# Layer-0 edge weighting and per-group table copies moved from the vector engine to the scalar engine, with four working buffers folded into one allocation

A Trainium2 kernel in raw Bass, reviewed for correctness before it was run.

## The reference

~~~python
import numpy as np
import jax
import jax.numpy as jnp
def _softmax(x, axis=-1):
    return jax.nn.softmax(x, axis=axis)
def _gelu(x):
    return jax.nn.gelu(x, approximate=True)
def _silu(x):
    return jax.nn.silu(x)
def _sigmoid(x):
    return jax.nn.sigmoid(x)
def _layernorm(x, axis=-1, eps=1e-05):
    m = jnp.mean(x, axis=axis, keepdims=True)
    v = jnp.var(x, axis=axis, keepdims=True)
    return (x - m) / jnp.sqrt(v + eps)
def _scatter_add(tgt, idx, src, axis=0):
    return tgt.at[idx].add(src)
def _segment_sum(src, seg, n):
    return jax.ops.segment_sum(src, seg, n)
kernel_name = 'mk_gnn_preln_d2_gnn_r8_0fe3b5'
def setup_inputs(seed: int=0):
    np.random.seed(seed)
    _w = jnp.asarray
    def _rec_inputs():
        import jax
        import jax.numpy as jnp
        _gk = jax.random.key(seed)
        x = -0.0005121 + 1.001 * jax.random.normal(jax.random.fold_in(_gk, 1), (6250, 64), jnp.float32)
        src = jax.random.randint(jax.random.fold_in(_gk, 2), (200000,), 0, 6250, jnp.int32)
        dst = jnp.minimum((6250 * jax.random.uniform(jax.random.fold_in(_gk, 3), (200000,)) ** 2.0).astype(jnp.int32), 49999)
        _o = jnp.argsort(dst, stable=True)
        src = src[_o]
        dst = dst[_o]
        edge_attr_64 = -2.25437e-05 + 0.999858 * jax.random.normal(jax.random.fold_in(_gk, 12), (200000, 64), jnp.float32)
        edge_weight = jax.random.uniform(jax.random.fold_in(_gk, 13), (200000,), jnp.float32, 0.0, 1)
        return (x, src, dst, edge_attr_64, edge_weight)
    x, src, dst, edge_attr_64, edge_weight = _rec_inputs()
    def _L0_gnn_setup():
        import jax, jax.numpy as jnp
        import numpy as np
        N_NODES = 6250
        N_EDGES = 100000
        D_IN = 64
        D_OUT = 64
        key = jax.random.key(seed)
        k_x, k_src, k_dst, k_w, k_b = jax.random.split(key, 5)
        x = jax.random.normal(k_x, (N_NODES, D_IN), dtype=jnp.float32)
        edge_src = jax.random.randint(k_src, (N_EDGES,), 0, N_NODES, dtype=jnp.int64)
        edge_dst = jax.random.randint(k_dst, (N_EDGES,), 0, N_NODES, dtype=jnp.int64)
        edge_w = jnp.ones((N_EDGES,), dtype=jnp.float32)
        W = jax.random.normal(k_w, (D_IN, D_OUT), dtype=jnp.float32) * (1.0 / np.sqrt(D_IN))
        b = jax.random.normal(k_b, (D_OUT,), dtype=jnp.float32) * 0.01
        return {'x': x, 'edge_src': edge_src, 'edge_dst': edge_dst, 'edge_w': edge_w, 'W': W, 'b': b}
    _L0_gnn_all = _L0_gnn_setup()
    _L0_gnn_in = {k: v for k, v in _L0_gnn_all.items() if k in ('W', 'b')}
    del _L0_gnn_all
    def _L1_gnn_setup():
        import jax, jax.numpy as jnp
        import numpy as np
        N_NODES = 12500
        N_EDGES = 125000
        D_NODE = 64
        D_EDGE = 64
        key = jax.random.key(seed)
        ks = jax.random.split(key, 8)
        node_features = jax.random.normal(ks[0], (N_NODES, D_NODE), dtype=jnp.float32)
        edge_features = jax.random.normal(ks[1], (N_EDGES, D_EDGE), dtype=jnp.float32)
        src = jax.random.randint(ks[2], (N_EDGES,), 0, N_NODES)
        tgt = jax.random.randint(ks[3], (N_EDGES,), 0, N_NODES)
        fan_msg = D_NODE + D_EDGE
        W_msg = jax.random.uniform(ks[4], (fan_msg, D_NODE), dtype=jnp.float32, minval=-1.0 / np.sqrt(fan_msg), maxval=1.0 / np.sqrt(fan_msg))
        b_msg = jnp.zeros((D_NODE,), dtype=jnp.float32)
        W_upd = jax.random.uniform(ks[5], (D_NODE, D_NODE), dtype=jnp.float32, minval=-1.0 / np.sqrt(D_NODE), maxval=1.0 / np.sqrt(D_NODE))
        b_upd = jnp.zeros((D_NODE,), dtype=jnp.float32)
        eps = jnp.zeros((1,), dtype=jnp.float32)
        return {'node_features': node_features, 'edge_features': edge_features, 'W_msg': W_msg, 'b_msg': b_msg, 'W_upd': W_upd, 'b_upd': b_upd, 'eps': eps, 'src': src, 'tgt': tgt}
    _L1_gnn_all = _L1_gnn_setup()
    _L1_gnn_in = {k: v for k, v in _L1_gnn_all.items() if k in ('W_msg', 'b_msg', 'W_upd', 'b_upd', 'eps')}
    del _L1_gnn_all
    return {'x': x, 'src': src, 'dst': dst, 'edge_attr_64': edge_attr_64, 'edge_weight': edge_weight, 'L0_gnn_W': _L0_gnn_in['W'], 'L0_gnn_b': _L0_gnn_in['b'], 'L1_gnn_W_msg': _L1_gnn_in['W_msg'], 'L1_gnn_b_msg': _L1_gnn_in['b_msg'], 'L1_gnn_W_upd': _L1_gnn_in['W_upd'], 'L1_gnn_b_upd': _L1_gnn_in['b_upd'], 'L1_gnn_eps': _L1_gnn_in['eps']}
def reference(x, src, dst, edge_attr_64, edge_weight, L0_gnn_W, L0_gnn_b, L1_gnn_W_msg, L1_gnn_b_msg, L1_gnn_W_upd, L1_gnn_b_upd, L1_gnn_eps):
    import jax
    import jax.numpy as jnp
    def _L0_gnn_ref(x, edge_src, edge_dst, edge_w, W, b):
        import jax, jax.numpy as jnp
        import numpy as np
        N_NODES = 6250
        N_EDGES = 100000
        D_IN = 64
        D_OUT = 64
        h = x @ W + b
        msgs = edge_w[:, None] * h[edge_src]
        agg = jax.ops.segment_sum(msgs, edge_dst, num_segments=N_NODES)
        deg = jax.ops.segment_sum(edge_w, edge_dst, num_segments=N_NODES)
        agg = agg / (deg[:, None] + 1e-06)
        return jax.nn.relu(agg)
    def _L1_gnn_ref(node_features, edge_features, W_msg, b_msg, W_upd, b_upd, eps, src, tgt):
        import jax, jax.numpy as jnp
        import numpy as np
        N_NODES = 12500
        N_EDGES = 125000
        D_NODE = 64
        D_EDGE = 64
        src_feats = node_features[src]
        msg_in = jnp.concatenate([src_feats, edge_features], axis=-1)
        messages = jax.nn.gelu(msg_in @ W_msg + b_msg)
        agg = jax.ops.segment_sum(messages, tgt, num_segments=node_features.shape[0])
        h = (1.0 + eps) * node_features + agg
        out = jax.nn.gelu(h @ W_upd + b_upd)
        return out
    h = jnp.maximum(_layernorm(x, axis=-1), 0.0)
    x = x + _L0_gnn_ref(h, src, dst, edge_weight, L0_gnn_W, L0_gnn_b)
    h = jnp.maximum(_layernorm(x, axis=-1), 0.0)
    x = x + _L1_gnn_ref(h, edge_attr_64, L1_gnn_W_msg, L1_gnn_b_msg, L1_gnn_W_upd, L1_gnn_b_upd, L1_gnn_eps, src, dst)
    return x
_drawn_inputs = setup_inputs
def setup_inputs(seed=0):
    import zlib
    import numpy as np
    out = dict(_drawn_inputs(seed))
    spreads = {'L1_gnn_b_msg': (0.0, 0.1), 'L1_gnn_b_upd': (0.0, 0.382)}
    factors = {'edge_weight': 3.58, 'L0_gnn_b': 8.0}
    for name, (base, spread) in spreads.items():
        noise = np.random.default_rng([zlib.crc32(name.encode()), seed]).standard_normal(out[name].shape)
        drawn = base * np.exp(spread * noise) if base else spread * noise
        out[name] = jnp.asarray(drawn.astype(out[name].dtype))
    for name, factor in factors.items():
        out[name] = (out[name] * factor).astype(out[name].dtype)
    return out
~~~

## The kernel before

This version passed the check below.

Parts that the change does not touch are left out, as marked.

~~~python
import concourse.bass as bass
from concourse import mybir
from contextlib import ExitStack
def two_layer_gnn(
    nc: bass.Bass,
    x: bass.AP,
    src: bass.AP,
    dst: bass.AP,
    edge_attr: bass.AP,
    edge_weight: bass.AP,
    W0: bass.AP,
    b0: bass.AP,
    W_msg: bass.AP,
    b_msg: bass.AP,
    W_upd: bass.AP,
    b_upd: bass.AP,
    eps: bass.AP,
    out: bass.AP,
):
    fp32 = mybir.dt.float32
    i32 = mybir.dt.int32
    u16 = mybir.dt.uint16
# ... lines 23 to 25 left out
    ALU = mybir.AluOpType
    ACT = mybir.ActivationFunctionType
    AX = mybir.AxisListType
    N, D = x.shape
    E = src.shape[0]
    P = 128
    PN = 125
    KN = 5
    CHUNK = PN * KN
    NC = N // CHUNK
    assert NC * CHUNK == N
    J = 8
    G = P * J
    SLOTS = 4
    NG = -(-E // G)
    NG = -(-NG // SLOTS) * SLOTS
    BODIES = NG // SLOTS
    LAST = NG - 1
    assert (NG - 1) * G < E <= NG * G
    TWICE = NG * G - E
    assert TWICE % J == 0
    WIN = 128
    MAXW = -(-N // WIN)
    DA = D + 1
    HALF = (P, NG - P)
    LN_EPS = 1e-5
    DEG_EPS = 1e-6
    NK = NC * KN
    JG = J - 1
    EXTRA = 2
    JP = [[JG - (layer == 0 and s == EXTRA) for s in range(SLOTS)] for layer in range(2)]
    SPLIT = 3
    PAIRS = NG // 2
    PE2 = 2 * P
    PE3 = 3 * P
    h0_table = nc.dram_tensor("h0_table", (N, D), fp32, kind="Internal").ap()
    p1_table = nc.dram_tensor("p1_table", (N, D), fp32, kind="Internal").ap()
    last_src = nc.dram_tensor("last_src", (2, NG, P), u16, kind="Internal").ap()
# ... lines 64 to 67 left out
    UC = 2
    UNITS = NC // UC
    UN = UC * KN
    UQ = UN // 2
    UD = UN * D
    BANK = 512
    assert UC * UNITS == NC and UQ == 5
    CONSTS = 7
    ctx = ExitStack()
    with ctx:
        def sb(name, shape, dt=fp32):
            return ctx.enter_context(nc.sbuf_tensor(name, shape, dt))
        def sem(name):
            return ctx.enter_context(nc.semaphore(name))
# ... lines 82 to 106 left out
        src_last = sb("src_last", [P, 2, 2, P], u16)
        src_tab = sb("src_tab", [P, NG * J], u16)
        dw_tab = sb("dw_tab", [P, NG, 2, J])
        stat = sb("stat", [P, 2, 4])
        stat_i = sb("stat_i", [P, 2, 1], i32)
        row_f = sb("row_f", [1, 3, NG])
        minus_row = sb("minus_row", [1, NG])
        row_i = sb("row_i", [1, NG, 4], i32)
        base_bc = sb("base_bc", [P, NG])
        x_sb = sb("x_sb", [PN, NC, KN * D])
        h_sb = sb("h_sb", [PN, NC, KN * D])
        sq = sb("sq", [PN, 2, UC, KN * D])
        ln_m = sb("ln_m", [PN, 6, NK])
        deg = sb("deg", [PN, 2, UC, KN])
        sums_sb = sb("sums_sb", [DA, N + WIN])
        hT = sb("hT", [P, 2, UQ * PN])
        idx = sb("idx", [P, SLOTS, J], i32)
        rows = sb("rows", [P, SLOTS, J, DA])
        ea = sb("ea", [P, SLOTS, J * D])
        eT = sb("eT", [P, J // 2 * P])
        pre = sb("pre", [P, 2, J * D])
        msg = sb("msg", [P, 2, J * D])
        dw = sb("dw", [P, 2, 2, J])
        onehot = sb("onehot", [P, 2, J, WIN])
        tick = sb("tick", [1, SLOTS])
        ps = ctx.enter_context(nc.psum_tensor("ps", [P, 8, 512], fp32))
        psW = [ps[:, 0, 0:WIN], ps[:, 7, 0:WIN]]
        psT = ps[:, 1, :]
        psM = ps[:, 2, :]
        psR = [ps[:, 3:5, :], ps[:, 5:7, :]]
        psU = [ps[:, 1 + 2 * i:3 + 2 * i, :] for i in range(2)]
        psN = [ps[:, 1 + i, :] for i in range(2)]
        psH = ps[:, 5:7, :]
        psP = [ps[:, 0, :], ps[:, 7, :]]
        psS = ps[:, 7, :]
# ... lines 142 to 226 left out
        def _(sp):
# ... lines 228 to 233 left out
            def load_edges(to, a, loaded):
                sp.dma_start(to[:, 0, :], a[0:P * G].rearrange("(r e) -> r e", e=G)).then_inc(loaded, 16)
                sp.dma_start(to[0:HALF[1] - 1, 1, :],
                             a[P * G:LAST * G].rearrange("(r e) -> r e", e=G)).then_inc(loaded, 16)
                sp.dma_start(to[HALF[1] - 1:HALF[1], 1, :],
                             a[E - G:E].rearrange("(r e) -> r e", e=G)).then_inc(loaded, 16)
# ... lines 240 to 260 left out
            sp.dma_start(W0_sb[0:D, 0:D], W0).then_inc(s_w, 16)
            sp.dma_start(W0_sb[D:DA, 0:D], b0.rearrange("(a n) -> a n", a=1)).then_inc(s_w, 16)
            sp.dma_start(bm_bc[:, :], b_msg.rearrange("(a n) -> a n", a=1).to_broadcast([PN, D])).then_inc(s_w, 16)
            for h in range(2):
                sp.dma_start(W1a_sb[h * D:(h + 1) * D, h * D:(h + 1) * D], W_msg[0:D, :]).then_inc(s_w, 16)
                sp.dma_start(W1b_sb[h * D:(h + 1) * D, h * D:(h + 1) * D], W_msg[D:2 * D, :]).then_inc(s_w, 16)
            sp.dma_start(Wu_sb[0:D, :], W_upd).then_inc(s_w, 16)
            sp.dma_start(Wu_sb[D:DA, :], b_upd.rearrange("(a n) -> a n", a=1)).then_inc(s_w, 16)
            sp.dma_start(eps_sb[:, :], eps.rearrange("(a n) -> a n", a=1).to_broadcast([P, 1])).then_inc(s_w, 16)
            def load_ea(g, s):
# ... lines 271 to 275 left out
            def next_bc(layer, b, s):
                sp.wait_ge(s_pick[layer], 2 * b + (s // 2 + 2))
                load_bc(layer, 2 * b + (s // 2 + 3), (s // 2 + 1) % 2)
            sp.wait_ge(s_pick[0], 1)
            load_bc(0, 2, 0)
            with sp.Fori(0, BODIES - 2) as b:
                for s in (0, 2):
                    next_bc(0, b, s)
            next_bc(0, BODIES - 2, 0)
            sp.wait_ge(s_pick[0], PAIRS)
            for i in range(2):
                load_bc(1, i, i)
            sp.wait_ge(s_pick[1], 1)
            load_bc(1, 2, 0)
            for u in range(UNITS):
# ... lines 291 to 298 left out
            for s in range(SLOTS):
                sp.wait_ge(s_et, (BODIES - 2) * SLOTS + s + 1)
                load_ea((BODIES - 1) * SLOTS + s, s)
                if s == 0:
# ... lines 303 to 308 left out
        def _(pool):
            nc.gpsimd.memset(ident[:, :], 0.0).then_inc(s_identf, 1)
            pool.wait_ge(s_identf, 1)
            nc.gpsimd.affine_select(out=ident[:, :], in_=ident[:, :], compare_op=ALU.not_equal, fill=1.0,
                                    base=0, pattern=[[-1, P]], channel_multiplier=1).then_inc(s_const, 1)
            nc.gpsimd.iota(iota_i[:, :], pattern=[[1, WIN]], base=0, channel_multiplier=0).then_inc(s_const, 1)
            nc.gpsimd.memset(rows[:, :, :, D:DA], 1.0).then_inc(s_const, 1)
            nc.gpsimd.iota(node_i[:, :], pattern=[[1, 1]], base=0,
                           channel_multiplier=KN).then_inc(s_const, 1)
# ... lines 318 to 324 left out
            for layer, table in ((0, h0_table), (1, p1_table)):
                if layer == 1:
                    pool.wait_ge(s_agg, UNITS)
                    nc.gpsimd.memset(sums_sb[D:DA, :], 1.0).then_inc(s_ones, 1)
                pool.wait_ge(s_tabw[layer], UNITS * 16)
                with pool.Fori(layer * BODIES + 1, (layer + 1) * BODIES + 1) as turn:
                    for s in range(SLOTS):
                        pool.wait_ge(s_const, CONSTS)
                        pool.wait_ge(s_idx[s], turn)
                        pool.wait_ge(s_used[s], turn)
                        for j in range(JP[layer][s]):
                            nc.gpsimd.indirect_dma_start(
                                out=rows[:, s, j, 0:D], out_offset=None, in_=table[:, :],
                                in_offset=bass.IndirectOffsetOnAxis(ap=idx[:, s, j:j + 1].bitcast(u32), axis=0),
                            ).then_inc(s_gat[s], 16)
        @block.scalar
        def _(act):
            def copy_idx(g, s):
                nc.scalar.copy(idx[:, s, :], src_tab[:, bass.ds(g * J, J)]).then_inc(s_idx[s], 1)
            def square(layer, u):
                act.wait_ge(s_sub[layer], u + 1)
                if u >= 2:
                    act.wait_ge(s_var[layer], u - 1)
                nc.scalar.activation(sq[:, u % 2, :, :], unit(h_sb, u), ACT.Square).then_inc(s_sq[layer], 1)
            def root(layer, u):
                at = slice(u * UN, (u + 1) * UN)
                act.wait_ge(s_var[layer], u + 1)
                nc.scalar.activation(ln_m[:, 3, at], ln_m[:, 2, at], ACT.Sqrt).then_inc(s_std[layer], 1)
            def high(layer, u):
                nc.scalar.copy(split_to(u)[:, :, 0:D], rows3(unit(h_sb, u))).then_inc(s_hi[layer], 1)
            def middle(layer, u):
                act.wait_ge(s_rest[layer], u + 1)
                nc.scalar.copy(split_to(u)[:, :, D:2 * D], rows3(sq[:, u % 2, :, :])).then_inc(s_mid[layer], 1)
            def take(first, to, done):
                for half in range(2):
                    r = HALF[half]
                    act.wait_ge(s_tr, first + half + 1)
                    for m in range(2):
                        last = nc.scalar.copy(
                            to[:, 4 * m:4 * m + 4, half * P:half * P + r],
                            psR[half][:, m, :].rearrange("p (j g) -> p j g", g=P)[:, :, 0:r])
                    last.then_inc(done, 1)
            for u in range(UNITS + 1):
                if u < UNITS:
                    square(0, u)
                if u:
                    root(0, u - 1)
            act.wait_ge(s_src, 48)
            nc.scalar.copy(src_last[:, 0, :, :], src_raw[:, 0, :].rearrange("r (p j) -> r j p", j=J)[:, JG - 1:J, :])
            nc.scalar.copy(src_last[0:HALF[1], 1, :, :],
                           src_raw[0:HALF[1], 1, :].rearrange("r (p j) -> r j p", j=J)[:, JG - 1:J, :]).then_inc(s_last, 1)
            take(0, src_tab[:, :].rearrange("p (g j) -> p j g", j=J), s_srct)
            act.wait_ge(s_srct, 2)
            for s in range(SLOTS):
                copy_idx(s, s)
            act.wait_ge(s_h[0], UNITS)
            for u in range(UNITS):
                high(0, u)
            take(2, dw_tab[:, :, 0, :].rearrange("p g j -> p j g"), s_dwt)
            for u in range(UNITS):
                middle(0, u)
            take(4, dw_tab[:, :, 1, :].rearrange("p g j -> p j g"), s_dwt)
            with act.Fori(0, BODIES - 1) as b:
                for s in range(SLOTS):
                    act.wait_ge(s_gat[s], (b + 1) * (16 * JP[0][s]))
                    copy_idx((b + 1) * SLOTS + s, s)
            for s in range(SLOTS):
                act.wait_ge(s_gat[s], BODIES * 16 * JP[0][s])
                copy_idx(s, s)
            act.wait_ge(s_scale, 1)
            for u in range(UNITS + 2):
                if u >= 2:
                    v = u - 2
                    act.wait_ge(s_ht, v + 1)
                    if v >= 2:
                        act.wait_ge(s_tab, v - 1)
                        act.wait_ge(s_seed[0], v - 1)
                    nc.scalar.copy(hT[:, v % 2, 0:4 * PN], psH[:, 0, 0:4 * PN])
                    nc.scalar.copy(hT[:, v % 2, 4 * PN:5 * PN], psH[:, 1, 0:PN]).then_inc(s_htc, 1)
                if u < UNITS:
                    square(1, u)
                if 1 <= u <= UNITS:
                    root(1, u - 1)
                if u >= 2:
                    act.wait_ge(s_htc, v + 1)
                    for q in range(UQ):
                        last = nc.scalar.activation(nodes_of(v * UN + 2 * q + 1), hT[D:P, v % 2, q * PN:(q + 1) * PN],
                                                    ACT.Copy, scale=scale1[D:P, 0:1])
                    last.then_inc(s_seed[1], 1)
            act.wait_ge(s_picked[0], NG)
            for u in range(UNITS):
                act.wait_ge(s_tabc, u + 1)
                high(1, u)
                if u:
                    middle(1, u - 1)
            middle(1, UNITS - 1)
            def message(b, s):
                act.wait_ge(s_et, b * SLOTS + (s + 1))
                nc.scalar.copy(eT[:, :], psT[:, :]).then_inc(s_etc, 1)
                act.wait_ge(s_used[s], b + (1 + BODIES + 1))
                act.wait_ge(s_done, b * SLOTS + (s + 1))
                nc.scalar.activation(msg[:, s % 2, :], pre[:, s % 2, :], ACT.Gelu_apprx_tanh).then_inc(s_msg, 1)
            with act.Fori(0, BODIES - 1) as b:
                for s in range(SLOTS):
                    message(b, s)
                    copy_idx((b + 1) * SLOTS + s, s)
            for s in range(SLOTS):
                message(BODIES - 1, s)
            for c in range(NC):
                act.wait_ge(s_fin_mm, c + 1)
                nc.scalar.activation(h_sb[:, c, :], psN[c % 2][0:PN, 0:KN * D], ACT.Gelu_apprx_tanh).then_inc(s_fin_g, 1)
        @block.tensor
        def _(pe):
            pe.wait_ge(s_const, CONSTS)
            def turn(a, half, to):
                r = HALF[half]
                v = a[0:r, half, :].rearrange("r (p j) -> r j p", j=J)
                for j in range(J):
                    last = nc.tensor.transpose(to[:, j // 4, (j % 4) * P:(j % 4) * P + r],
                                               v[:, j, :], ident[0:r, 0:r])
                last.then_inc(s_tr, 1)
# ... lines 446 to 461 left out
            nc.tensor.matmul(psS[:, 0:NG], ones_row[:, :], row_f[:, 0, :],
                             start=True, stop=True).then_inc(s_base_ps, 1)
            pe.wait_ge(s_wt, 48)
            for half in range(2):
                pe.wait_ge(s_dwt, half + 1)
                turn(w_raw, half, psR[half])
            def gather(layer, b, s, shift):
                g = b * SLOTS + (s + shift)
                pair = 2 * b + (s + shift) // 2
                at = (s + shift) % 2 * P
                pe.wait_ge(s_pick[layer], pair + 1)
                if shift:
                    pe.wait_ge(s_prow[layer], g)
                for n in range(NK):
                    last = nc.tensor.matmul(psG[(s + shift) % 2], pick[(s + shift) // 2 % 2][0:PN, n, at:at + P],
                                            parts[:, n, :], start=(n == 0), stop=(n == NK - 1))
                last.then_inc(s_picked[layer], 1)
            def extra(q):
# ... lines 480 to 482 left out
                return last
            def next_extra(b, s, last_body):
                if s == 0:
                    extra(2)
                elif s == 1:
                    extra(3).then_inc(s_xpicked, 1)
                elif s == 2 and not last_body:
                    pe.wait_ge(s_half, b + 1)
                    pe.wait_ge(s_xrow, b + 1)
                    extra(0)
                elif s == 3 and not last_body:
                    extra(1).then_inc(s_xused, 1)
            def windows(layer, b, s, lhs, width):
                g = b * SLOTS + s
                pe.wait_ge(s_oh[layer], b * SLOTS + (s + 1))
                pe.wait_ge(s_acc[layer], b * SLOTS + (s + 1))
                def product(done):
                    for j in range(J):
                        last = nc.tensor.matmul(psW[s % 2][0:width, :], lhs(j), onehot[:, s % 2, j, :],
                                                start=(j == 0), stop=(j == J - 1))
                    last.then_inc(done[layer], 1)
                product(s_win)
                count = pe.value_load(row_i[0:1, bass.ds(g, 1), 1], min_val=1, max_val=MAXW)
                with pe.If(count > 1):
                    before = pe.value_load(row_i[0:1, bass.ds(g, 1), 2], min_val=0, max_val=MAXW * NG)
                    with pe.Fori(0, count - 1) as i:
                        pe.wait_ge(s_more_oh[layer], before + i + 1)
                        product(s_more_win)
            pe.wait_ge(s_parts[0], UNITS)
            pe.wait_ge(s_dwt, 4)
            gather(0, 0, 0, 0)
            extra(0)
            extra(1).then_inc(s_xused, 1)
            pe.wait_ge(s_tables, 1)
            def first(b, last_body):
                for s in range(SLOTS):
                    if not (last_body and s == SLOTS - 1):
                        gather(0, b, s, 1)
                    next_extra(b, s, last_body)
                    pe.wait_ge(s_gat[s], (b + 1) * (16 * JP[0][s]))
                    pe.wait_ge(s_prow[0], b * SLOTS + (s + 2))
                    if s == EXTRA:
                        pe.wait_ge(s_xrow, b + 1)
                    windows(0, b, s, lambda j, s=s: rows[:, s, j, :], DA)
            with pe.Fori(0, BODIES - 1) as b:
                first(b, False)
            first(BODIES - 1, True)
            for s in range(SLOTS):
                pe.wait_ge(s_used[s], BODIES + 1)
            pe.wait_ge(s_acc[0], NG + 2)
            pe.wait_ge(s_w, 16 * 10)
            def sums_product(sums, c, W, width, to):
                v = sums[:, c * CHUNK:(c + 1) * CHUNK].rearrange("f (p k) -> f k p", k=KN)
                for k in range(KN):
                    last = nc.tensor.matmul(to[0:PN, k * width:(k + 1) * width], v[:, k, :], W,
                                            start=True, stop=True)
                return last
            for u in range(UNITS + 2):
                if u < UNITS:
                    if u >= 2:
                        pe.wait_ge(s_x1, u - 1)
                    for i in range(UC):
                        last = sums_product(sums_sb, u * UC + i, W0_sb[:, :], DA, psU[u % 2][:, i, :])
                    last.then_inc(s_agg, 1)
                if u >= 2:
# ... lines 548 to 551 left out
                    flat = unit(h_sb, v).rearrange("p c e -> p (c e)")
                    for q in range(UQ):
                        last = nc.tensor.transpose(psH[:, q // 4, q % 4 * PN:(q % 4 + 1) * PN],
                                                   flat[:, q * P:(q + 1) * P], ident[0:PN, 0:PN])
# ... lines 556 to 563 left out
                    last.then_inc(s_tab, 1)
            def edge_transpose(b, s, shift):
                slot = (s + shift) % SLOTS
                g = b * SLOTS + (s + shift)
                pe.wait_ge(s_ea[slot], (b + (s + shift) // SLOTS + 1) * 16)
                if shift:
                    pe.wait_ge(s_etc, g)
# ... lines 571 to 573 left out
                last.then_inc(s_et, 1)
            def edge_product(b, s, shift):
                g = b * SLOTS + (s + shift)
                pe.wait_ge(s_etc, g + 1)
                if shift:
                    pe.wait_ge(s_used[s], b + (1 + BODIES + 1))
                for q in range(J // 2):
                    last = nc.tensor.matmul(psM[:, q * P:(q + 1) * P], eT[:, q * P:(q + 1) * P],
                                            W1b_sb[:, :], start=True, stop=True)
                last.then_inc(s_em, 1)
            pe.wait_ge(s_tabc, UNITS)
# ... lines 585 to 587 left out
            edge_product(0, 0, 0)
            def second(b, last_body):
                for s in range(SLOTS):
                    if not (last_body and s == SLOTS - 1):
                        edge_transpose(b, s, 1)
                        gather(1, b, s, 1)
                        edge_product(b, s, 1)
                    pe.wait_ge(s_msg, b * SLOTS + (s + 1 + 2))
                    windows(1, b, s, lambda j, s=s: msg[:, s % 2, j * D:(j + 1) * D], D)
            with pe.Fori(0, BODIES - 1) as b:
                second(b, False)
            second(BODIES - 1, True)
            pe.wait_ge(s_done, NG + 2)
            pe.wait_ge(s_ones, 1)
            pe.wait_ge(s_acc[1], NG + 2)
            for c in range(NC):
                if c >= 2:
                    pe.wait_ge(s_fin_g, c - 1)
                sums_product(sums_sb, c, Wu_sb[:, :], D, psN[c % 2]).then_inc(s_fin_mm, 1)
        @block.vector
        def _(dve):
            at = [0, 0]
            def meta(ins):
                at[0] += 1
                ins.then_inc(s_dvm, 1)
# ... lines 613 to 619 left out
            step(nc.vector.memset(W0_sb[:, :], 0.0))
            nc.vector.memset(W0_sb[D:DA, D:DA], 1.0)
            nc.vector.memset(ones_row[:, :], 1.0).then_inc(s_const, 1)
            def m(q, u):
# ... lines 624 to 631 left out
            def variance(layer, u):
                dve.wait_ge(s_sq[layer], u + 1)
                step(nc.vector.tensor_reduce(m(4, u), rows3(sq[:, u % 2, :, :]), AX.X, ALU.add))
                nc.vector.tensor_scalar(m(2, u), m(4, u), 1.0 / D, LN_EPS,
                                        ALU.mult, ALU.add).then_inc(s_var[layer], 1)
            def normed(layer, u):
                dve.wait_ge(s_std[layer], u + 1)
                step(nc.vector.reciprocal(m(5, u), m(3, u)))
                nc.vector.scalar_tensor_tensor(out=rows3(unit(h_sb, u)), in0=rows3(unit(h_sb, u)), scalar=0.0,
                                               in1=mb(5, u), op0=ALU.max, op1=ALU.mult).then_inc(s_h[layer], 1)
            def rest(layer, u):
                dve.wait_ge(s_hi[layer], u + 1)
# ... lines 644 to 664 left out
            for half in range(2):
# ... lines 666 to 668 left out
                meta(nc.vector.tensor_tensor(stat[0:r, half, 2:3], stat[0:r, half, 1:2], stat[0:r, half, 0:1],
                                             ALU.subtract))
                meta(nc.vector.tensor_copy(stat_i[0:r, half, :], stat[0:r, half, 2:3]))
                meta(nc.vector.tensor_scalar(stat_i[0:r, half, :], stat_i[0:r, half, :], 7, None,
                                             ALU.logical_shift_right))
                last = nc.vector.tensor_scalar_add(stat[0:r, half, 3:4], stat_i[0:r, half, :], 1.0)
            last.then_inc(s_stats, 1)
            dve.wait_ge(s_stat_t, 1)
            meta(nc.vector.tensor_copy(row_f[:, 0:2, :],
                                       psS[0:1, :].rearrange("a (q g) -> a q g", q=2)[:, :, 0:NG]))
            nc.vector.tensor_tensor_scan(row_f[:, 2, :], row_f[:, 1, :], minus_row[:, :], 0.0,
                                         ALU.add, ALU.add).then_inc(s_rowf, 1)
            dve.wait_ge(s_rowf, 1)
            meta(nc.vector.scalar_tensor_tensor(out=row_f[:, 2, :], in0=row_f[:, 2, :], scalar=1.0,
                                                in1=row_f[:, 1, :], op0=ALU.add, op1=ALU.subtract))
            meta(nc.vector.tensor_copy(row_i[:, :, 0:3].rearrange("a g q -> a q g"), row_f[:, :, :]))
            rest(0, 0)
            rest(0, 1)
            dve.wait_ge(s_base_ps, 1)
            meta(nc.vector.tensor_copy(base_bc[:, :], psS[:, 0:NG]))
            dve.wait_ge(s_dwt, 2)
            meta(nc.vector.tensor_tensor(dw_tab[:, :, 0, :], dw_tab[:, :, 0, :],
                                         base_bc[:, :].unsqueeze(2).to_broadcast([P, NG, J]), ALU.subtract))
            meta(nc.vector.memset(dw_tab[0:TWICE // J, LAST, 0, :], -1e6))
            def onehots(layer, par, done):
                for j in range(J):
                    if layer == 0:
                        last = nc.vector.tensor_scalar(onehot[:, par, j, :], iota[:, :], dw[:, par, 0, j:j + 1],
                                                       dw[:, par, 1, j:j + 1], ALU.is_equal, ALU.mult)
                    else:
                        last = nc.vector.tensor_scalar(onehot[:, par, j, :], iota[:, :], dw[:, par, 0, j:j + 1],
                                                       None, ALU.is_equal)
                last.then_inc(done, 1)
            def first_onehots(layer, b, s, shift):
                g = b * SLOTS + (s + shift)
                par = (s + shift) % 2
                nc.vector.tensor_copy(dw[:, par, :, :], dw_tab[:, bass.ds(g, 1), :, :].rearrange(
                    "p a q j -> p (a q) j")).then_inc(s_dw[layer], 1)
                dve.wait_ge(s_dw[layer], b * SLOTS + (s + shift + 1))
                onehots(layer, par, s_oh[layer])
            def width(layer, i):
                return PE3 if layer == 0 and i == 0 else PE2
            def offsets(layer, i, turn, q):
                w = width(layer, i)
                dve.wait_ge(s_bc[layer][i], turn * (32 if w == PE3 else 16))
                nc.vector.tensor_scalar(src_off[:, 0:w], src_bc[:, i, 0:w], node_f[:, 0:1], None,
                                        ALU.subtract).then_inc(s_off[layer], 1)
                dve.wait_ge(s_off[layer], q + 1)
            def pick_half(layer, i, half):
                w = width(layer, i)
                for n in range(half * NK // 2, (half + 1) * NK // 2):
                    last = nc.vector.tensor_scalar(pick[i][0:PN, n, 0:w], src_off[:, 0:w],
                                                   float(n // KN * CHUNK + n % KN), None, ALU.is_equal)
                if half == 1:
                    last.then_inc(s_pick[layer], 1)
                return last
            def next_pick(layer, b, s):
                if s % 2:
                    dve.wait_ge(s_picked[layer], b * SLOTS + (s + 1))
                    if layer == 0 and s == 1:
                        dve.wait_ge(s_xused, b + 1)
                    offsets(layer, (s + 3) // 2 % 2, b + ((s + 3) // 4 + 1), 2 * b + (s + 3) // 2)
                    last = pick_half(layer, (s + 3) // 2 % 2, 0)
                    if layer == 0 and s == 1:
                        last.then_inc(s_half, 1)
                else:
                    pick_half(layer, (s // 2 + 1) % 2, 1)
            def first_pick(layer):
                offsets(layer, 0, 1, 0)
                pick_half(layer, 0, 0)
                pick_half(layer, 0, 1)
            def second_pick(layer):
                dve.wait_ge(s_pick[layer], 1)
                offsets(layer, 1, 1, 1)
                pick_half(layer, 1, 0)
            def picked_rows(layer, b, s, shift):
                slot = (s + shift) % SLOTS
                dve.wait_ge(s_picked[layer], b * SLOTS + (s + shift + 1))
                nc.vector.tensor_reduce(rows[:, slot, JG, 0:D], psG[slot % 2].rearrange("p (q d) -> p d q", q=SPLIT),
                                        AX.X, ALU.add).then_inc(s_prow[layer], 1)
            def extra_rows(b):
                dve.wait_ge(s_xpicked, b + 1)
                nc.vector.tensor_reduce(rows[:, EXTRA, JG - 1, 0:D], psX.rearrange("p (q d) -> p d q", q=SPLIT),
                                        AX.X, ALU.add).then_inc(s_xrow, 1)
            def windows_of(b, s):
                g = b * SLOTS + s
                base = dve.value_load(row_i[0:1, bass.ds(g, 1), 0], min_val=0, max_val=N - 1)
                count = dve.value_load(row_i[0:1, bass.ds(g, 1), 1], min_val=1, max_val=MAXW)
                return base, count
            def sums(layer, b, s, width, base, count):
                g = b * SLOTS + s
                par = s % 2
                dve.wait_ge(s_win[layer], b * SLOTS + (s + 1))
                dve.wait_ge(s_acc[layer], b * SLOTS + (s + 2))
                to = sums_sb[0:width, bass.ds(base, WIN)]
                nc.vector.tensor_tensor(to, to, psW[par][0:width, :], ALU.add).then_inc(s_acc[layer], 1)
                with dve.If(count > 1):
                    before = dve.value_load(row_i[0:1, bass.ds(g, 1), 2], min_val=0, max_val=MAXW * NG)
                    dve.wait_ge(s_acc[layer], b * SLOTS + (s + 3))
                    dve.sem_inc(s_passed, 1)
                    with dve.Fori(0, count - 1) as i:
                        k = before + i + 1
                        nc.vector.tensor_scalar_add(dw[:, par, 0, :], dw[:, par, 0, :],
                                                    -float(WIN)).then_inc(s_more_dw[layer], 1)
                        dve.wait_ge(s_more_dw[layer], k)
                        onehots(layer, par, s_more_oh[layer])
                        dve.wait_ge(s_more_win[layer], k)
                        at_node = nc.s_assert_within(base + i * WIN + WIN, 0, N - 1, skip_runtime_bounds_check_because=(
                            "a group has just enough windows to reach its greatest target, which is below N"))
                        to = sums_sb[0:width, bass.ds(at_node, WIN)]
                        nc.vector.tensor_tensor(to, to, psW[par][0:width, :], ALU.add).then_inc(s_more_acc[layer], 1)
                        dve.wait_ge(s_more_acc[layer], k)
                nc.vector.memset(tick[:, s:s + 1], 0.0).then_inc(s_used[s] if layer == 0 else s_done, 1)
            for u in range(UNITS):
                low(0, u)
                if u + 2 < UNITS:
                    rest(0, u + 2)
            dve.wait_ge(s_tr, 6)
            first_pick(0)
            dve.wait_ge(s_dwt, 4)
            nc.vector.memset(tick[:, :], 0.0).then_inc(s_tables, 1)
            dve.wait_ge(s_zero, 1)
            first_onehots(0, 0, 0, 0)
            second_pick(0)
            picked_rows(0, 0, 0, 0)
            def first(b, last_body):
                for s in range(SLOTS):
                    if not (last_body and s == SLOTS - 1):
                        first_onehots(0, b, s, 1)
                    if not last_body or s == 0:
                        next_pick(0, b, s)
                    if last_body and s == 1:
                        dve.wait_ge(s_picked[0], NG - 2)
                        dve.wait_ge(s_xpicked, BODIES)
                        first_pick(1)
                    base, count = windows_of(b, s)
                    if not (last_body and s == SLOTS - 1):
                        picked_rows(0, b, s, 1)
                        if s == 1:
                            extra_rows(b)
                    else:
                        dve.wait_ge(s_picked[0], NG)
                        second_pick(1)
                    sums(0, b, s, DA, base, count)
            with dve.Fori(0, BODIES - 1) as b:
                first(b, False)
            first(BODIES - 1, True)
            def residual(u):
                dve.wait_ge(s_agg, u + 1)
                agg = psU[u % 2][0:PN, :, 0:KN * DA].rearrange("p c (k f) -> p c k f", f=DA)
                xu = unit(x_sb, u).rearrange("p c (k d) -> p c k d", d=D)
                hu = unit(h_sb, u).rearrange("p c (k d) -> p c k d", d=D)
                step(nc.vector.tensor_scalar_add(deg[:, 0, :, :], agg[:, :, :, D], DEG_EPS))
                step(nc.vector.reciprocal(deg[:, 1, :, :], deg[:, 0, :, :]))
                step(nc.vector.tensor_tensor(hu, agg[:, :, :, 0:D],
                                             deg[:, 1, :, :].unsqueeze(3).to_broadcast([PN, UC, KN, D]), ALU.mult))
                nc.vector.scalar_tensor_tensor(out=xu, in0=hu, scalar=0.0, in1=xu,
                                               op0=ALU.max, op1=ALU.add).then_inc(s_x1, 1)
# ... lines 827 to 860 left out
            for u in range(UNITS):
                if u + 1 < UNITS:
                    rest(1, u + 1)
                low(1, u)
            def message_sum(b, s, shift):
                slot = (s + shift) % SLOTS
                g = b * SLOTS + (s + shift)
                dve.wait_ge(s_em, g + 1)
                dve.wait_ge(s_gat[slot], BODIES * 16 * JP[0][slot] + (b + (s + shift) // SLOTS + 1) * (16 * JG))
                dve.wait_ge(s_prow[1], g + 2)
                dve.wait_ge(s_msg, g + 1)
                nc.vector.tensor_tensor(pre[:, slot % 2, :].rearrange("p (j d) -> p j d", d=D),
                                        psM.rearrange("p (j d) -> p j d", d=D), rows[:, slot, :, 0:D],
                                        ALU.add).then_inc(s_used[slot], 1)
            first_onehots(1, 0, 0, 0)
            picked_rows(1, 0, 0, 0)
            message_sum(0, 0, 0)
            def second(b, last_body):
                for s in range(SLOTS):
                    if not (last_body and s == SLOTS - 1):
# ... lines 881 to 894 left out
_INS = ["x", "src", "dst", "edge_attr_64", "edge_weight", "L0_gnn_W", "L0_gnn_b", "L1_gnn_W_msg",
        "L1_gnn_b_msg", "L1_gnn_W_upd", "L1_gnn_b_upd", "L1_gnn_eps"]
_OUTS = [((6250, 64), "float32")]
def kernel(**inputs):
# ... lines 899 to 904 left out
    for name in _INS:
        a = _np.ascontiguousarray(inputs[name])
        arrays[f"in_{name}_dram"] = a
        args.append(nc.dram_tensor(f"in_{name}_dram", a.shape, _mybir.dt.from_np(a.dtype), kind="ExternalInput").ap())
    for i, (shape, dtype) in enumerate(_OUTS):
        dt = _mybir.dt.from_np(_np.dtype(dtype))
        args.append(nc.dram_tensor(f"out_{i}_dram", shape, dt, kind="ExternalOutput").ap())
# ... lines 912 to 916 left out
~~~

## The change

The vector engine limits the layer-0 edge loop, so the edge weight is taken out of the one-hot build. The scalar engine now scales each gathered row by its weight into `wrows`, which the tensor engine multiplies by a plain 0/1 one-hot. The scalar engine also copies each group's targets and weights into a four-slot `dw`, two groups ahead, for both layers. To make room, `pre`, `msg`, `wrows` and `hT` become views of one buffer, `room`, and `s_used` and `s_done` are recounted to match.

~~~diff
--- before.py
+++ after.py
@@ -118,16 +118,18 @@
         sq = sb("sq", [PN, 2, UC, KN * D])
         ln_m = sb("ln_m", [PN, 6, NK])
         deg = sb("deg", [PN, 2, UC, KN])
         sums_sb = sb("sums_sb", [DA, N + WIN])
-        hT = sb("hT", [P, 2, UQ * PN])
         idx = sb("idx", [P, SLOTS, J], i32)
         rows = sb("rows", [P, SLOTS, J, DA])
         ea = sb("ea", [P, SLOTS, J * D])
         eT = sb("eT", [P, J // 2 * P])
-        pre = sb("pre", [P, 2, J * D])
-        msg = sb("msg", [P, 2, J * D])
-        dw = sb("dw", [P, 2, 2, J])
+        room = sb("room", [P, 4 * J * D])
+        pre = room[:, 0:2 * J * D].rearrange("p (i e) -> p i e", i=2)
+        msg = room[:, 2 * J * D:].rearrange("p (i e) -> p i e", i=2)
+        wrows = room[:, 0:2 * J * DA].rearrange("p (i j f) -> p i j f", i=2, j=J)
+        hT = room[:, 0:2 * UQ * PN].rearrange("p (i e) -> p i e", i=2)
+        dw = sb("dw", [P, SLOTS, 2, J])
         onehot = sb("onehot", [P, 2, J, WIN])
         tick = sb("tick", [1, SLOTS])
         ps = ctx.enter_context(nc.psum_tensor("ps", [P, 8, 512], fp32))
         psW = [ps[:, 0, 0:WIN], ps[:, 7, 0:WIN]]
@@ -338,8 +340,11 @@
                                 in_offset=bass.IndirectOffsetOnAxis(ap=idx[:, s, j:j + 1].bitcast(u32), axis=0),
                             ).then_inc(s_gat[s], 16)
         @block.scalar
         def _(act):
+            def copy_dw(layer, g, slot):
+                nc.scalar.copy(dw[:, slot, :, :].rearrange("p q j -> p (q j)"),
+                               dw_tab[:, bass.ds(g, 1), :, :].rearrange("p a q j -> p (a q j)")).then_inc(s_dw[layer], 1)
             def copy_idx(g, s):
                 nc.scalar.copy(idx[:, s, :], src_tab[:, bass.ds(g * J, J)]).then_inc(s_idx[s], 1)
             def square(layer, u):
                 act.wait_ge(s_sub[layer], u + 1)
@@ -383,15 +388,36 @@
             take(2, dw_tab[:, :, 0, :].rearrange("p g j -> p j g"), s_dwt)
             for u in range(UNITS):
                 middle(0, u)
             take(4, dw_tab[:, :, 1, :].rearrange("p g j -> p j g"), s_dwt)
+            act.wait_ge(s_tables, 1)
+            act.wait_ge(s_dwt, 4)
+            for s in range(2):
+                copy_dw(0, s, s)
+            def first(b, last_body):
+                for s in range(SLOTS):
+                    g = b * SLOTS + s
+                    act.wait_ge(s_gat[s], (b + 1) * (16 * JP[0][s]))
+                    if last_body:
+                        copy_idx(s, s)
+                    else:
+                        copy_idx((b + 1) * SLOTS + s, s)
+                    act.wait_ge(s_done, g + 1)
+                    if last_body and s >= 2:
+                        copy_dw(1, s - 2, s - 2)
+                    else:
+                        copy_dw(0, g + 2, (s + 2) % SLOTS)
+                    act.wait_ge(s_dw[0], g + 1)
+                    act.wait_ge(s_prow[0], g + 2)
+                    if s == EXTRA:
+                        act.wait_ge(s_xrow, b + 1)
+                    for j in range(J):
+                        last = nc.scalar.activation(wrows[:, s % 2, j, :], rows[:, s, j, :], ACT.Copy,
+                                                    scale=dw[:, s, 1, j:j + 1])
+                    last.then_inc(s_used[s], 1)
             with act.Fori(0, BODIES - 1) as b:
-                for s in range(SLOTS):
-                    act.wait_ge(s_gat[s], (b + 1) * (16 * JP[0][s]))
-                    copy_idx((b + 1) * SLOTS + s, s)
-            for s in range(SLOTS):
-                act.wait_ge(s_gat[s], BODIES * 16 * JP[0][s])
-                copy_idx(s, s)
+                first(b, False)
+            first(BODIES - 1, True)
             act.wait_ge(s_scale, 1)
             for u in range(UNITS + 2):
                 if u >= 2:
                     v = u - 2
@@ -421,16 +447,19 @@
             def message(b, s):
                 act.wait_ge(s_et, b * SLOTS + (s + 1))
                 nc.scalar.copy(eT[:, :], psT[:, :]).then_inc(s_etc, 1)
                 act.wait_ge(s_used[s], b + (1 + BODIES + 1))
-                act.wait_ge(s_done, b * SLOTS + (s + 1))
+                act.wait_ge(s_done, b * SLOTS + (NG + s + 1))
                 nc.scalar.activation(msg[:, s % 2, :], pre[:, s % 2, :], ACT.Gelu_apprx_tanh).then_inc(s_msg, 1)
             with act.Fori(0, BODIES - 1) as b:
                 for s in range(SLOTS):
                     message(b, s)
+                    copy_dw(1, b * SLOTS + (s + 2), (s + 2) % SLOTS)
                     copy_idx((b + 1) * SLOTS + s, s)
             for s in range(SLOTS):
                 message(BODIES - 1, s)
+                if s < 2:
+                    copy_dw(1, NG - SLOTS + s + 2, s + 2)
             for c in range(NC):
                 act.wait_ge(s_fin_mm, c + 1)
                 nc.scalar.activation(h_sb[:, c, :], psN[c % 2][0:PN, 0:KN * D], ACT.Gelu_apprx_tanh).then_inc(s_fin_g, 1)
         @block.tensor
@@ -518,18 +547,14 @@
                 for s in range(SLOTS):
                     if not (last_body and s == SLOTS - 1):
                         gather(0, b, s, 1)
                     next_extra(b, s, last_body)
-                    pe.wait_ge(s_gat[s], (b + 1) * (16 * JP[0][s]))
-                    pe.wait_ge(s_prow[0], b * SLOTS + (s + 2))
-                    if s == EXTRA:
-                        pe.wait_ge(s_xrow, b + 1)
-                    windows(0, b, s, lambda j, s=s: rows[:, s, j, :], DA)
+                    pe.wait_ge(s_used[s], b + 2)
+                    windows(0, b, s, lambda j, s=s: wrows[:, s % 2, j, :], DA)
             with pe.Fori(0, BODIES - 1) as b:
                 first(b, False)
             first(BODIES - 1, True)
-            for s in range(SLOTS):
-                pe.wait_ge(s_used[s], BODIES + 1)
+            pe.wait_ge(s_done, NG + 2)
             pe.wait_ge(s_acc[0], NG + 2)
             pe.wait_ge(s_w, 16 * 10)
             def sums_product(sums, c, W, width, to):
                 v = sums[:, c * CHUNK:(c + 1) * CHUNK].rearrange("f (p k) -> f k p", k=KN)
@@ -596,9 +621,9 @@
                     windows(1, b, s, lambda j, s=s: msg[:, s % 2, j * D:(j + 1) * D], D)
             with pe.Fori(0, BODIES - 1) as b:
                 second(b, False)
             second(BODIES - 1, True)
-            pe.wait_ge(s_done, NG + 2)
+            pe.wait_ge(s_done, 2 * NG + 2)
             pe.wait_ge(s_ones, 1)
             pe.wait_ge(s_acc[1], NG + 2)
             for c in range(NC):
                 if c >= 2:
@@ -688,25 +713,17 @@
             meta(nc.vector.tensor_copy(base_bc[:, :], psS[:, 0:NG]))
             dve.wait_ge(s_dwt, 2)
             meta(nc.vector.tensor_tensor(dw_tab[:, :, 0, :], dw_tab[:, :, 0, :],
                                          base_bc[:, :].unsqueeze(2).to_broadcast([P, NG, J]), ALU.subtract))
-            meta(nc.vector.memset(dw_tab[0:TWICE // J, LAST, 0, :], -1e6))
-            def onehots(layer, par, done):
+            nc.vector.memset(dw_tab[0:TWICE // J, LAST, 0, :], -1e6).then_inc(s_tables, 1)
+            def onehots(slot, done):
                 for j in range(J):
-                    if layer == 0:
-                        last = nc.vector.tensor_scalar(onehot[:, par, j, :], iota[:, :], dw[:, par, 0, j:j + 1],
-                                                       dw[:, par, 1, j:j + 1], ALU.is_equal, ALU.mult)
-                    else:
-                        last = nc.vector.tensor_scalar(onehot[:, par, j, :], iota[:, :], dw[:, par, 0, j:j + 1],
-                                                       None, ALU.is_equal)
+                    last = nc.vector.tensor_scalar(onehot[:, slot % 2, j, :], iota[:, :], dw[:, slot, 0, j:j + 1],
+                                                   None, ALU.is_equal)
                 last.then_inc(done, 1)
             def first_onehots(layer, b, s, shift):
-                g = b * SLOTS + (s + shift)
-                par = (s + shift) % 2
-                nc.vector.tensor_copy(dw[:, par, :, :], dw_tab[:, bass.ds(g, 1), :, :].rearrange(
-                    "p a q j -> p (a q) j")).then_inc(s_dw[layer], 1)
                 dve.wait_ge(s_dw[layer], b * SLOTS + (s + shift + 1))
-                onehots(layer, par, s_oh[layer])
+                onehots((s + shift) % SLOTS, s_oh[layer])
             def width(layer, i):
                 return PE3 if layer == 0 and i == 0 else PE2
             def offsets(layer, i, turn, q):
                 w = width(layer, i)
@@ -724,8 +741,9 @@
                 return last
             def next_pick(layer, b, s):
                 if s % 2:
                     dve.wait_ge(s_picked[layer], b * SLOTS + (s + 1))
+                    dve.wait_ge(s_pick[layer], 2 * b + (s + 3) // 2)
                     if layer == 0 and s == 1:
                         dve.wait_ge(s_xused, b + 1)
                     offsets(layer, (s + 3) // 2 % 2, b + ((s + 3) // 4 + 1), 2 * b + (s + 3) // 2)
                     last = pick_half(layer, (s + 3) // 2 % 2, 0)
@@ -767,27 +785,25 @@
                     dve.wait_ge(s_acc[layer], b * SLOTS + (s + 3))
                     dve.sem_inc(s_passed, 1)
                     with dve.Fori(0, count - 1) as i:
                         k = before + i + 1
-                        nc.vector.tensor_scalar_add(dw[:, par, 0, :], dw[:, par, 0, :],
+                        nc.vector.tensor_scalar_add(dw[:, s, 0, :], dw[:, s, 0, :],
                                                     -float(WIN)).then_inc(s_more_dw[layer], 1)
                         dve.wait_ge(s_more_dw[layer], k)
-                        onehots(layer, par, s_more_oh[layer])
+                        onehots(s, s_more_oh[layer])
                         dve.wait_ge(s_more_win[layer], k)
                         at_node = nc.s_assert_within(base + i * WIN + WIN, 0, N - 1, skip_runtime_bounds_check_because=(
                             "a group has just enough windows to reach its greatest target, which is below N"))
                         to = sums_sb[0:width, bass.ds(at_node, WIN)]
                         nc.vector.tensor_tensor(to, to, psW[par][0:width, :], ALU.add).then_inc(s_more_acc[layer], 1)
                         dve.wait_ge(s_more_acc[layer], k)
-                nc.vector.memset(tick[:, s:s + 1], 0.0).then_inc(s_used[s] if layer == 0 else s_done, 1)
+                nc.vector.memset(tick[:, s:s + 1], 0.0).then_inc(s_done, 1)
             for u in range(UNITS):
                 low(0, u)
                 if u + 2 < UNITS:
                     rest(0, u + 2)
             dve.wait_ge(s_tr, 6)
             first_pick(0)
-            dve.wait_ge(s_dwt, 4)
-            nc.vector.memset(tick[:, :], 0.0).then_inc(s_tables, 1)
             dve.wait_ge(s_zero, 1)
             first_onehots(0, 0, 0, 0)
             second_pick(0)
             picked_rows(0, 0, 0, 0)
@@ -799,8 +815,9 @@
                         next_pick(0, b, s)
                     if last_body and s == 1:
                         dve.wait_ge(s_picked[0], NG - 2)
                         dve.wait_ge(s_xpicked, BODIES)
+                        dve.wait_ge(s_pick[0], PAIRS)
                         first_pick(1)
                     base, count = windows_of(b, s)
                     if not (last_body and s == SLOTS - 1):
                         picked_rows(0, b, s, 1)
~~~

## The check

The check is the build for the chip, then a run in the instruction-level simulator with its race detector on. The run must end, and the outputs must be finite and agree with the reference within bounds. The ways it can end:

A. it passes
B. a data race: two accesses to the same memory (SBUF, PSUM or DRAM) that nothing orders, a PSUM bank conflict among them
C. a semaphore race: a wait that different increments can meet, or an increment or clear that is not ordered with a wait and can change what the wait sees
D. deadlock or hang: instructions wait on each other for ever, whether the build finds the cycle, the simulator stops, or the run times out
E. NaN or inf turns up in an output or on the way
F. wrong values: finite, but they differ from the reference by more than the check allows
G. a read of memory that was never written or still holds another tile's data, or an access out of bounds
H. the build refuses the kernel: no space, an operand or instruction that the hardware rules do not allow, or a check of the builder such as low-precision accumulation
I. the chip stops the program with an error

## The review, before the run

Sizes: NG = 196, BODIES = 49, SLOTS = 4, PAIRS = 98. The old waits imply starting credits of 1 in each `s_used[s]`, 2 in `s_done`, 2 in `s_acc` and 1 in `s_prow`.

**`dw` slots.** At group g the scalar engine waits `s_done >= g + 1`, so group g-2 is done. It then fills slot (g+2)%4, which held g-2.
- `s_done` comes from the `tick` memset after the extra-window loop. The repeated subtraction on `dw[:, s, 0, :]` and its one-hots are therefore finished.
- `s_dw[0]` gets 2 + 48·4 + 2 = 196 increments.
- The last body loads layer-1 groups 0 and 1 into slots 0 and 1, after groups 192 and 193 are done.
- In layer 1, `message` waits `NG + g + 1`. For g = 0 and 1 that means layer-0 groups 194 and 195 have left slots 2 and 3. `s_dw[1]` also reaches 196.

**`wrows`.** One of the two halves is written at g and read by the tensor engine after `pe.wait_ge(s_used[s], b + 2)`. Extra windows read the same half again. The rewrite at g+2 waits `s_done >= g + 3`, which is after those windows. Safe.

**`rows`.** The Pool engine refills a slot once `s_used` shows the scalar reads are finished. The vector write of column `JG` for g+4 follows `s_win` of g, which follows `s_used`. The `s_prow` and `s_xrow` waits moved to the scalar engine with the read. The ones column was set before any gather.

**`room`.** It holds 2048 floats. `wrows` covers 0–1039, `hT` 0–1249, `pre` 0–1023 and `msg` 1024–2047.
- `wrows` to `hT`: the tensor engine waits `s_done >= NG + 2` before the transposes that lead to `s_ht`, and the scalar write of `hT` waits for `s_ht`.
- `hT` to `pre`: `message_sum` waits `s_em`. That needs `s_etc`, which follows the scalar seed reads, and it follows the tensor engine's `s_tabc` wait, which covers its own `hT` reads. Vector seed reads precede `low(1, u)`, whose parts feed the first layer-1 pick.
- `msg` follows `pre` through `s_used`.

**Lost self-synchronisation.** The old `first_onehots` made the vector engine wait for its own copy, which also fenced `src_off` reuse.
- The new `s_pick` waits replace it. At s = 1 the value is 2b+2, reached at s = 0. At s = 3 it is 2b+3, reached at s = 2.
- `PAIRS` = 98 is reached at s = 0 of the last body, before `first_pick(1)`.
- Other vector reuse is fenced: `onehot` by `s_win` or `s_more_win`, `sums_sb` by `s_acc` and `s_more_acc`, `pick` by `s_picked`.

**Cycles.** Vector iteration g needs `dw` of g+1, copied early in scalar iteration g-1. Up to that copy, that iteration needs g-3 done, the scaling of g-2 finished and the gathers of g-1 landed (`s_gat`). Scalar iteration g needs `s_prow` of g, produced in vector iteration g-1 before its `sums`. The tensor engine issues the picks and extra rows before waiting on `s_used`. No cycle.

**Start.** `s_tables` now fires after the `dw_tab` memset, which follows the waited `base_bc` read of bank 7. The scalar engine also waits `s_dwt >= 4` for its own weight transposes. `windows` still waits `s_oh`, so the earlier `s_tables` exposes no bank.

**Mixed increments.** `s_used` passes from the scalar engine (up to 50) to the vector engine in layer 1, ordered through `s_win`. The final `s_done` is 2·196 + 2, as waited.

**Shapes and numerics.** The 16-element `dw` copy is contiguous, and the largest dynamic index is 193. `ACT.Copy` with a per-partition scale was already in use. The ones column times the weight gives the degree. Padding stays masked by -1e6. SBUF use falls.

Least trusted: the `room` hand-over between layers, along with the starting credit of `s_done`. That credit must now exist before layer 0, and its code is not shown.

A 0.83, B 0.06, C 0.02, D 0.04, E 0.01, F 0.02, G 0.01, H 0.01, I 0.00

Forecast: A

## The result

The version passed the check.

## An earlier try

An earlier version of this change failed with a data race:

~~~text
RaceCondition: Single-core race (core 0)
WRITE(src_off) without proper synchronization with prior op READ(src_off) which is DVE instruction #191, but this WRITE is only synchronized with DVE instructions through #158.
Prior Instruction I-3636 : DVE TensorScalarPtr out=[dt.bfloat16@pick_all_set+31744:[[32000, 125], [1, 256]]] in=[dt.int16@src_off_set:[[384, 125], [1, 256]], 5629] op0=AluOpType.is_equal reverse0=False op1=AluOpType.bypass reverse1=False apply_transpose=False is_tensor_scalar_addr=False is_scalar_tensor_tensor=False is_tensor_tensor_scan=False negate_second_output=False  update:S[pick0_ready]++1
Current Instruction I-3758 : DVE TensorScalarPtr wait:S[src_broadcast0_0]>=R[DVE_tmp_3755] out=[dt.int16@src_off_set:[[384, 125], [1, 384]]] in=[dt.uint16@src_bc_set:[[768, 125], [1, 384]], dt.float32@node_f_set:[[1, 125], [1, 1]]] op0=AluOpType.subtract reverse0=False op1=AluOpType.bypass reverse1=False apply_transpose=False is_tensor_scalar_addr=False is_scalar_tensor_tensor=False is_tensor_tensor_scan=False negate_second_output=False  update:S[src_offset0_ready]++1
~~~

From that version to this one:

~~~diff
--- before.py
+++ after.py
@@ -736,18 +736,19 @@
                 for n in range(half * NK // 2, (half + 1) * NK // 2):
                     last = nc.vector.tensor_scalar(pick[i][0:PN, n, 0:w], src_off[:, 0:w],
                                                    float(n // KN * CHUNK + n % KN), None, ALU.is_equal)
                 if half == 1:
                     last.then_inc(s_pick[layer], 1)
                 return last
             def next_pick(layer, b, s):
                 if s % 2:
                     dve.wait_ge(s_picked[layer], b * SLOTS + (s + 1))
+                    dve.wait_ge(s_pick[layer], 2 * b + (s + 3) // 2)
                     if layer == 0 and s == 1:
                         dve.wait_ge(s_xused, b + 1)
                     offsets(layer, (s + 3) // 2 % 2, b + ((s + 3) // 4 + 1), 2 * b + (s + 3) // 2)
                     last = pick_half(layer, (s + 3) // 2 % 2, 0)
                     if layer == 0 and s == 1:
                         last.then_inc(s_half, 1)
                 else:
                     pick_half(layer, (s // 2 + 1) % 2, 1)
             def first_pick(layer):
@@ -809,18 +810,19 @@
             def first(b, last_body):
                 for s in range(SLOTS):
                     if not (last_body and s == SLOTS - 1):
                         first_onehots(0, b, s, 1)
                     if not last_body or s == 0:
                         next_pick(0, b, s)
                     if last_body and s == 1:
                         dve.wait_ge(s_picked[0], NG - 2)
                         dve.wait_ge(s_xpicked, BODIES)
+                        dve.wait_ge(s_pick[0], PAIRS)
                         first_pick(1)
                     base, count = windows_of(b, s)
                     if not (last_body and s == SLOTS - 1):
                         picked_rows(0, b, s, 1)
                         if s == 1:
                             extra_rows(b)
                     else:
                         dve.wait_ge(s_picked[0], NG)
                         second_pick(1)
~~~

## Which parts matter

Each of these was run through the same check:

- the change without its part at lines 692 to 774 (from `meta(nc.vector.memset(dw_tab[0:TWICE // J, LAST, 0, :], -1e6))`) of the kernel before: failed with a data race ("RaceCondition: Single-core race (core 0) / READ(dw_tab) without proper synchronization with prior op WRITE(dw_tab) which is Activation instruction #35, but this READ is only synchronized with Activation instructions through #34. / Prior Instruction I-556 : ACT TensorCopy wait:S[edge_array_transposed]>=5 out=[dt.float32@dw_tab_set+8:[[3136, 128], [1, 4], [16, 128]]] in=[dt.float32@ps_set+1536:[[4096, 128], [1, 512]]] ")
- the change without its part at lines 781 to 803 (from `nc.vector.memset(tick[:, s:s + 1], 0.0).then_inc(s_used[s] if layer ==`) of the kernel before: deadlocked ("DeadlockException: Deadlock detected! / simulate(): machine quiescent with 5 timeline(s) still parked — deadlock: /   core 0 I-1515: parked on SemWait { wait: SyncWait { sync_type: semaphore, id: 207, ant_name: Some("rows_used2"), wait_mode: sem_ge_reg, wait_value: None, wait_reg: Some("PE_tmp_1234") }, receive_overhead_ns: 12 }")

## Why

The pass rests mainly on fences that had to be replaced when work moved from the vector engine to the scalar engine.

**`src_off`, decided by the earlier try.** The old `first_onehots` copied `dw` on the vector engine and then waited for `s_dw`. Through its own later copy, that wait covered every earlier vector instruction. Once the scalar engine raises `s_dw`, the wait no longer says that the vector engine has finished reading `src_off`.

The earlier try raced there. The prior read is 256 wide and raises `pick0_ready`, so it is the second half for buffer 1, issued at s = 0. The write is 384 wide, which `width` gives only for layer 0, buffer 0; inside the loop that is s = 1.

The repair is `dve.wait_ge(s_pick[layer], 2 * b + (s + 3) // 2)`:
- `first_pick` makes the count 1.
- In body b, s = 0 makes it 2b+2 and s = 2 makes it 2b+3.
- The waits at s = 1 and s = 3 ask for exactly 2b+2 and 2b+3.

A value one lower is reached by the pick before and would not cover this read (not run). The increments are earlier vector instructions, so the wait closes no cycle. `dve.wait_ge(s_pick[0], PAIRS)` does the same before `first_pick(1)`: s = 0 of the last body makes the count 98. Both lines came in together, so no run shows that each is needed.

**`dw_tab`.** Without the part at lines 692 to 774, the check found an unordered read against a scalar write that waits for `edge_array_transposed` to reach 5. That write is the first half of `take(4, ...)`, the weights. In that mix the vector engine copies `dw_tab` again, but its `dve.wait_ge(s_dwt, 4)` is gone. No printed line raises `s_tables` there, so the scalar copies should not start, and the reader must be the vector copy; the quoted text does not name it.

In the passing version the reader is the scalar engine. It waits for `s_tables`, which follows the vector edits, and for `s_dwt` 4, its own transposed weights.

**`s_done` and `s_used`.** In layer 0 of the tensor engine, `pe.wait_ge(s_used[s], b + 2)` stands before `windows`. In the scalar engine's `first`, `act.wait_ge(s_done, g + 1)` stands before the scaling that ends in `last.then_inc(s_used[s], 1)`.

Without the part at lines 781 to 803, the layer-0 `tick` memset raises `s_used` instead of `s_done`. With a starting credit of 2, the scalar engine passes groups 0 and 1 and stops at group 2, needing 3. The tensor engine then waits for the scalar engine on `s_used[2]`. The report names `rows_used2`, which fits, and a credit of 0 or 1 would have parked it on slot 0 or 1. In the passing version `s_done` means "group finished" in both layers, hence `NG + s + 1` in `message` and `2 * NG + 2` at the end.

**`wrows` and `dw`.** Scalar group g waits until group g-2 is finished, extra windows included. It then reuses that group's `dw` slot and its half of `wrows`. Waiting for `g` instead of `g + 1` would let the copy overwrite targets still in use (not run).

**`room`.** `wrows` gives way to `hT` behind `pe.wait_ge(s_done, NG + 2)`, which precedes the transposes that lead to `s_ht`. `hT` gives way to `pre` behind `s_em`, which follows the scalar engine's seed reads and the `s_tabc` wait.

**Not settled.** Each left-out part bundled several lines, so the `PAIRS` wait is not isolated, and neither part held the scalar engine's own `s_dwt` wait. No run removed the sharing of `room`, and part of that chain lies in left-out lines. No timing is shown.

## On a chip

The pass covers the build, simulated values and ordering only. Agreement on a chip remains to be measured; whether the shift of work to the scalar engine saves time rests on nothing shown.

## The review in hindsight

The forecast was right. The deciding step was "The old `first_onehots` made the vector engine wait for its own copy, which also fenced `src_off` reuse", followed by the counts 2b+2, 2b+3 and 98 for the new waits. That is the fence the earlier try lacked, recognised in the diff without the tool report.

The review also chose well where to place least trust. It asked whether the starting credit of `s_done` exists before layer 0. The deadlock with a part left out, parked on `rows_used2`, fits a credit of exactly 2. Its other doubt, the `room` hand-over, was argued through waits that the printed code mostly supports; no run tested it separately.

Its remark that the scalar engine waits `s_dwt >= 4` for its own transposes named the fence that has to stand before any read of the weights in `dw_tab`. The run with the vector copies put back, and no such wait on that engine, raced on that table. No real flaw stands out.

## What to carry to other kernels

When an instruction moves to another engine, list what its old completion wait also fenced on the engine it leaves. Here a wait on a small copy had been protecting the reuse of `src_off`, an unrelated buffer. When the reader of a table moves, check that a wait still covers the table's writes for it, its own or one ahead of a signal that it waits for; in the `dw_tab` race the reader had neither. When a semaphore changes its producer or meaning, recount its starting credit, each trip's increments and every later wait together: a half-converted count deadlocked.
